# A change to a kernel

A Trainium2 kernel in raw Bass. Each change is traced through the code before it is run; then its result is given, and at the end why.

## The inputs

From the reference program:

~~~python
kernel_name = 'mk_gps_d2_gnn_r8_c6ac77'
~~~

The reference program's inputs, by name, type and shape:

~~~text
x: float32 [1250, 1024]
src: int32 [20000]
dst: int32 [20000]
edge_weight: float32 [20000]
L0_gnn_qmask: float32 [50, 60, 2]
L0_gnn_W1: float32 [1024, 512]
L0_gnn_b1: float32 [512]
L0_gnn_gate_w: float32 [4, 1024, 1]
L0_gnn_gate_b: float32 [4, 1]
L0_mix_Wq: float32 [1024, 1024]
L0_mix_bq: float32 [1024]
L0_mix_Wk: float32 [1024, 1024]
L0_mix_bk: float32 [1024]
L0_mix_Wv: float32 [1024, 1024]
L0_mix_bv: float32 [1024]
L0_mix_Wo: float32 [1024, 1024]
L0_mix_bo: float32 [1024]
L0_ffn_gate: float32 [1024, 8]
L0_ffn_experts_w1: float32 [8, 1024, 512]
L0_ffn_experts_w2: float32 [8, 512, 1024]
L0_ffn_experts_w3: float32 [8, 1024, 512]
L1_gnn_bias: float32 [1024]
L1_mix_q_w: float32 [1024, 1024]
L1_mix_q_b: float32 [1024]
L1_mix_k_w: float32 [1024, 1024]
L1_mix_k_b: float32 [1024]
L1_mix_v_w: float32 [1024, 1024]
L1_mix_v_b: float32 [1024]
L1_mix_o_w: float32 [1024, 1024]
L1_mix_o_b: float32 [1024]
L1_ffn_w_gate: int32 [384, 1024]
L1_ffn_w_up: int32 [384, 1024]
L1_ffn_w_down: int32 [1024, 384]
~~~

## The kernel

This version passes the check below. Parts that the changes do not touch are left out, as marked.

~~~python
from contextlib import contextmanager, ExitStack
import math
import numpy as np
import concourse.bass as bass
from concourse import mybir
F32, F32R, I32, U32, U16, BF16 = (mybir.dt.float32, mybir.dt.float32r, mybir.dt.int32, mybir.dt.uint32,
                                  mybir.dt.uint16, mybir.dt.bfloat16)
ALU = mybir.AluOpType
ACT = mybir.ActivationFunctionType
AX = mybir.AxisListType
P = 128
N = 1250
E = 20000
D = 1024
# ... lines 15 to 18 left out
NT = len(CUTS) - 1
TM = N
PITCH = -(-N // P) * P
TC = 10
# ... lines 23 to 25 left out
EP, EK = 125, 160
NBUCK = TC * TC
# ... lines 28 to 38 left out
        self.sem = sem
# ... lines 40 to 45 left out
class Phase:
# ... lines 47 to 58 left out
    def raises(self, n, order, each=1):
        return Signal(self.sem(n), order, each)
# ... lines 61 to 66 left out
    def sb(self, n, shape, d=F32):
        return self.ctx.enter_context(self.nc.sbuf_tensor(f"{self.tag}_{n}", shape, d))
    def banks(self, count):
        return [self.ctx.enter_context(self.nc.psum_tensor(f"{self.tag}_bank{i}", [P, 512], F32))
# ... lines 71 to 84 left out
class Ahead:
# ... lines 86 to 88 left out
    def load(self, e, w_dram, s):
        e.dma_start(self.raw[:, s], w_dram[self.units[s]]).then_inc(self.loaded[s].sem, 16)
class Weights:
    def __init__(self, raw, kept, scale=None):
        self.raw, self.hi, self.lo, self.scale = raw, kept[:, 0], kept[:, 1], scale
# ... lines 94 to 129 left out
def identity(e, t, consts):
    e.memset(t[:], 1.0).then_inc(consts.sem)
    e.wait_ge(*consts["one"])
    e.affine_select(out=t[:], in_=t[:], compare_op=ALU.is_equal, fill=0.0, base=0,
                    pattern=[[1, P]], channel_multiplier=-1).then_inc(consts.sem)
# ... lines 135 to 143 left out
class Norm:
    def __init__(self, p, chunks=range(TC), rows=rows_of, depth=2):
        self.rows, self.depth = rows, depth
# ... lines 147 to 150 left out
    def at(self, t, c):
        return t[0:self.rows(c), c % self.depth:c % self.depth + 1]
    def moments_of(self, e, x, c):
        r, b = self.rows(c), c % self.depth
        for h in range(2):
            e.bn_stats(self.moments[0:r, b, h], x[:, h * (D // 2):(h + 1) * (D // 2)])
        e.drain()
        e.bn_aggr(self.mean[0:r, b], flat(self.moments[0:r, b]))
        e.drain()
        e.tensor_scalar(self.at(self.ve, c), self.mean[0:r, b, 1:2], EPS, None, ALU.add)
        e.drain()
        e.reciprocal(self.at(self.rv, c), self.at(self.ve, c)).then_inc(self.inverse.sem)
# ... lines 163 to 165 left out
    def scale(self, e, out, x, c):
        y, z, ve = (self.at(t, c) for t in (self.y, self.z, self.ve))
        e.wait_ge(*self.rooted[c])
        e.scalar_tensor_tensor(z, y, ve, y, ALU.mult, ALU.mult)
        e.drain()
        e.tensor_scalar(z, z, -0.5, 1.5, ALU.mult, ALU.add)
        e.drain()
        e.tensor_tensor(y, y, z, ALU.mult)
        e.drain()
        return e.tensor_scalar(out, x, self.mean[0:self.rows(c), c % self.depth, 0:1], y, ALU.subtract, ALU.mult)
class Resident:
# ... lines 177 to 195 left out
    def load(self, e, w_dram, u):
        s = u % self.slots
        if u - self.slots >= self.made:
            e.wait_ge(*self.low[u - self.slots])
        e.dma_start(self.raw[:, s], w_dram[u]).then_inc(self.signals[s].sem, 16)
    def make_high(self, e, u):
        s = u % self.slots
        e.wait_ge(*self.loaded[u])
        e.activation(self.hi[u], self.raw[:, s], ACT.Copy).then_inc(self.high.sem)
# ... lines 205 to 214 left out
def sort_and_embed(nc, xh, xl, x_dram, w_dram, bias_dram, x1, res, dram, idx, pay, spill, raw, then, xa, kept, ps, room, place, lent, xb):
    RING, PB, HR, LR, QC, TR, SHIFT = 4, 12, 3, 4, 16, 4, 17
    NB = 102
# ... lines 218 to 222 left out
    assert all(v * OVER >> SHIFT == v // TP for v in range(N)) and EP < P and EK < 256 and EP < 256 and EK % QC == 0
    with Phase(nc, "em") as p:
        sb = p.sb
        C, U = range(TC), range(KC)
# ... lines 227 to 230 left out
        ld, consts = p.raises("ld", ["bias"], 16), p.raises("consts", ["one", "ident"])
        normed, turned, high, low = (p.raises(n_, C) for n_ in ("normed", "turned", "high", "low"))
        done, evicted, summed = (p.raises(n_, C) for n_ in ("done", "evicted", "summed"))
        PIECES, QS = range(NP), range(EK // QC)
        wide = lambda i: min(PB, NB - i * PB)
        groups = [(i, j) for i in PIECES for j in range(wide(i) // 3)]
        last = lambda i: (i, wide(i) // 3 - 1)
        e_in, sconsts = p.raises("e_in", ["src", "dst", "wgt"], 16), p.raises("sconsts", ["ones", "rows", "tri"])
        keyed, key_turned, keys_in_rows = (p.raises(n_, o) for n_, o in (
            ("keyed", ["key"]), ("key_turned", ["low", "high"]), ("keys_in_rows", ["key"])))
        keys_out = p.raises("keys_out", ["low", "high"], 16)
        keys_in = [p.raises(f"keys_in{b}", range(b, len(QS), TR), 16) for b in range(TR)]
        hot_done, picked, piece_summed = (p.raises(n_, PIECES) for n_ in ("hot_done", "picked", "piece_summed"))
        ranked, local = p.raises("ranked", groups), p.raises("local", groups)
        cnt_out = [p.raises(f"cnt_out{b}", range(b, NP, LR), 16) for b in range(LR)]
        cnt_in, offs = (p.raises(n_, [n_], 16) for n_ in ("cnt_in", "offs"))
        fill = p.raises("fill", range(8), 16)
        beyond, spread, based, shown, found, offset = (p.raises(n_, [n_]) for n_ in (
            "beyond", "spread", "based", "shown", "found", "offset"))
        hot_turned, gathered = p.raises("hot_turned", QS), p.raises("gathered", QS)
        first = Ahead(p, raw.rearrange("p s (h n) -> p (s h) n", n=NH), U, "first")
# ... lines 252 to 256 left out
        ident = sb("ident", [P, P])
        src, dst, wgt = sb("src", [EP, EK], I32), sb("dst", [EP, EK], I32), sb("wgt", [EP, EK])
        hs, hd = sb("hs", [EP, EK], I32), sb("hd", [EP, EK], I32)
        fs, fd, fhs, fhd = sb("fs", [EP, EK]), sb("fd", [EP, EK]), sb("fhs", [EP, EK]), sb("fhd", [EP, EK])
        key, keyb = sb("key", [EP, EK]), sb("keyb", [EP, EK], BF16)
        iob, bid, cid = sb("iob", [P, NB, 4], BF16), sb("bid", [P, 1]), sb("cid", [P, 2 * P], BF16)
        tri, ones, eye = sb("tri", [P, P], BF16), sb("ones", [P, P], BF16), sb("eye", [P, P], BF16)
        hot = room.take([EP, HR, PB, EK], BF16)
        own, lent = sb("loc", [EP + 1, LR - 1, PB, EK], BF16), lent[0:EP + 1].bitcast(BF16)
        loc = lambda i: own[:, i % LR] if i % LR < LR - 1 else lent.rearrange("p (b k) -> p b k", b=PB)
        hot_t = lambda q: raw.bitcast(BF16)[0:NBUCK, (q + 2) % TR, 0:QC * EP]
        rank, cnt, incl = room.take([EP, EK], F32), room.take([NBUCK, EK], BF16), sb("incl", [NBUCK, EK])
        bsi, bhi, blo = sb("bsi", [NBUCK, EK], I32), hs[0:NBUCK], hd[0:NBUCK]
        packs = sb("packs", [P, EK * 4], BF16)
        key_t, gm = packs[:, 0:2 * EP].rearrange("p (h n) -> p h n", n=EP), packs[0:NBUCK].rearrange("p (k f) -> p k f", f=4)
        tot, toti, nch, excl, past = (sb("tot", [NBUCK, 1]), sb("toti", [NBUCK, 1], I32), sb("nch", [NBUCK, 1], BF16),
                                      sb("excl", [NBUCK, 1]), sb("past", [NBUCK, 1]))
        ends = sb("ends", [NBUCK, 2 * P], BF16)
# ... lines 275 to 279 left out
        pos, ob, over, posi, lo7, hi7, idf, hif = fs, fd, wgt, src, hs, hd, fhs, fhd
        px = [two_banks(ps, 2 * b).rearrange("p (k n) -> p k n", n=P) for b in range(2)]
        py, pg = [ps[:, 4 + b] for b in range(2)], two_banks(ps, 6)
        got = pg[0:EP, 0:4 * EK].rearrange("p (k f) -> p k f", f=4)
        part = pg[0:EP, 512:512 + 3 * EK]
        pn = pg[:, 1000:1004]
# ... lines 286 to 289 left out
        def _(e):
            def load(c):
                if c >= RING:
                    e.wait_ge(*x_out[c % RING][c - RING])
                e.dma_start(slot(c)[0:rows_of(c)], x_dram[tokens(c)]).then_inc(x_in[c % RING].sem, 16)
            def load_hot(q):
# ... lines 296 to 307 stand in the diff
            load(3)
            e.wait_ge(*key_turned["high"])
            e.dma_start(dram["key_rows"][0:P], key_t[:, 0]).then_inc(keys_out.sem, 16)
            e.dma_start(dram["key_rows"][P:EK], key_t[0:EK - P, 1]).then_inc(keys_out.sem, 16)
            e.wait_ge(*sconsts["ones"])
            for s in range(8):
                e.dma_start(dram["slots"][:, s * NCH // 2:(s + 1) * NCH // 2], empty[:]).then_inc(fill.sem, 16)
            for c in C:
# ... lines 316 to 323 left out
                if c == 8:
                    e.wait_ge(*offset["offset"])
                    e.dma_start(dram["offs"], off[:]).then_inc(offs.sem, 16)
                if c == 8:
                    e.wait_ge(*gathered[6])
                    ahead.load(e, then, 0)
                if c == 9:
                    for s in (1, 2, 3):
                        e.wait_ge(*gathered[6 + s])
                        ahead.load(e, then, s)
# ... lines 334 to 337 left out
                for i in (2 * c, 2 * c + 1):
                    if i < NP:
                        e.wait_ge(*local[last(i)])
                        e.dma_start(dram["cnts"][i * PB:i * PB + wide(i)],
                                    loc(i)[EP:EP + 1, 0:wide(i)]).then_inc(cnt_out[i % LR].sem, 16)
                if c + RING < TC:
                    load(c + RING)
                if c == GROUPS_AT[-1]:
                    for i in range(NP - LR, NP):
                        e.wait_ge(*cnt_out[i % LR][i])
                    e.dma_start(cnt[:], dram["cnts"][0:NBUCK]).then_inc(cnt_in.sem, 16)
# ... lines 349 to 353 left out
        def _(e):
            identity(e, ident, consts)
            e.memset(tri[:], 1.0)
            e.memset(eye[:], 1.0)
            e.memset(ones[:], 1.0)
            e.memset(empty[:], -1.0).then_inc(sconsts.sem)
            e.wait_ge(*sconsts["ones"])
            e.iota(iob[:], [[1, NB], [0, 4]], base=0, channel_multiplier=0, allow_small_or_imprecise_dtypes=True)
            e.iota(bid[:], [[0, 1]], base=0, channel_multiplier=1, allow_small_or_imprecise_dtypes=True)
            e.iota(cid[:], [[1, 2 * P]], base=0, channel_multiplier=0,
                   allow_small_or_imprecise_dtypes=True).then_inc(sconsts.sem)
            e.affine_select(out=eye[:], in_=eye[:], compare_op=ALU.is_equal, fill=0.0, base=0,
                            pattern=[[1, P]], channel_multiplier=-1)
            e.affine_select(out=tri[:], in_=tri[:], compare_op=ALU.is_gt, fill=0.0, base=0,
                            pattern=[[1, P]], channel_multiplier=-1).then_inc(sconsts.sem)
        @block.tensor
        def _(e):
            def turn(c):
                r, b = rows_of(c), c % 2
                e.wait_ge(*normed[c])
                if c >= 2:
                    e.wait_ge(*low[c - 2])
                for k in U:
                    m = e.transpose(px[b][:, k, 0:r], xn[0:r, b, k * P:(k + 1) * P], ident[0:r, 0:r])
                m.then_inc(turned.sem)
            def count(m):
# ... lines 380 to 382 left out
                if m == 0:
                    e.wait_ge(*key_turned["high"])
                else:
                    e.wait_ge(*local[groups[m - 1]])
                e.matmul(pg[0:EP + 1, 0:3 * EK], tri[0:EP, 0:EP + 1], flat(hot[:, i % HR, 3 * j:3 * j + 3]),
                         start=True, stop=True).then_inc(ranked.sem)
            def add(m):
# ... lines 390 to 392 left out
                a = e.matmul(part, eye[0:EP, 0:EP], flat(loc(i)[0:EP, 3 * j:3 * j + 3]),
                             start=m == 0, stop=m == len(groups) - 1)
                if (i, j) == last(i):
                    a.then_inc(piece_summed.sem)
            def gather(q):
                e.wait_ge(*hot_turned[q])
                for k in range(QC):
# ... lines 400 to 413 stand in the diff
                if c >= 2:
                    e.wait_ge(*evicted[c - 2])
                for k in U:
                    if c == 0:
# ... lines 418 to 428 left out
                    if c == 6 and k == 5:
                        e.wait_ge(*beyond["beyond"])
                        e.matmul(pn[0:NBUCK, 0:1], tri[0:NBUCK, 0:NBUCK], nch[:], start=True, stop=True)
                        e.matmul(pn[:, 1:2], ones[0:NBUCK], nch[:], start=True, stop=True).then_inc(spread.sem)
                    if c == 6 and k == KC - 1:
                        e.wait_ge(*based["based"])
# ... lines 435 to 437 left out
                        gather(GATHER_AT[c][k - KC + 4])
                    if c == 7 and k == 0:
                        e.wait_ge(*shown["shown"])
                        for t in range(2):
# ... lines 442 to 448 stand in the diff
        @block.scalar
        def _(e):
            def split(c):
                r = rows_of(c)
                e.wait_ge(*turned[c])
                e.activation(xh[:, :, tokens(c)], px[c % 2][:, :, 0:r], ACT.Copy).then_inc(high.sem)
            def take(m):
                i, j = groups[m]
                e.wait_ge(*ranked[i, j])
                if j == 0 and i >= LR:
                    e.wait_ge(*piece_summed[i - LR])
                    e.wait_ge(*cnt_out[i % LR][i - LR])
# ... lines 461 to 473 stand in the diff
                    take(m)
                if c + 1 < TC:
                    split(c + 1)
                for m in mine[2:4]:
# ... lines 478 to 485 left out
        def _(e):
            d = e.drain
            def moments_of(c):
                e.wait_ge(*x_in[c % RING][c])
                n.moments_of(e, slot(c)[0:rows_of(c)], c)
            def scale(c):
                r = rows_of(c)
                if c >= 2:
                    e.wait_ge(*turned[c - 2])
                n.scale(e, xn[0:r, c % 2], slot(c)[0:r], c).then_inc(normed.sem)
# ... lines 496 to 500 left out
            def make_hot(i):
# ... lines 502 to 505 left out
                e.tensor_tensor(by4(hot[:, i % HR, 0:wide(i)]), by4(keyb[:].unsqueeze(1).broadcast_to([EP, wide(i), EK])),
                                iob[0:EP, b].unsqueeze(2).broadcast_to([EP, wide(i), EK // 4, 4]),
                                ALU.is_equal).then_inc(hot_done.sem)
            def pick(i):
                e.wait_ge(*local[last(i)])
                o = loc(i)[0:EP, 0:wide(i)]
                e.tensor_tensor(o, o, hot[:, i % HR, 0:wide(i)], ALU.mult).then_inc(picked.sem)
# ... lines 513 to 519 stand in the diff
            e.tensor_scalar(hs[:], fs[:], float(OVER), None, ALU.mult)
            e.tensor_scalar(hd[:], fd[:], float(OVER), None, ALU.mult)
            d()
            e.tensor_scalar(hs[:], hs[:], SHIFT, None, ALU.arith_shift_right)
            e.tensor_scalar(hd[:], hd[:], SHIFT, None, ALU.arith_shift_right)
            d()
            e.tensor_copy(fhs[:], hs[:])
# ... lines 527 to 536 stand in the diff
            e.wait_ge(*sconsts["rows"])
            make_hot(0)
            for u in range(2, 5):
                w.make_low(e, u)
            make_hot(1)
            for u in range(5, KC):
                w.make_low(e, u)
            moments_of(2)
            e.wait_ge(*ld["bias"])
            for c in C:
                r, b = rows_of(c), c % 2
                if c + 1 < TC:
                    split(c + 1)
                if c == 0:
# ... lines 551 to 565 stand in the diff
                    e.wait_ge(*cnt_in["cnt_in"])
                    e.tensor_tensor_scan(incl[:], cnt[:], cnt[:], 0.0, ALU.add, ALU.max)
                    d()
                    e.tensor_scalar(tot[:], incl[:, EK - 1:EK], float(HOME * P), 0.0, ALU.subtract, ALU.max)
# ... lines 570 to 577 left out
                    e.tensor_copy(nch[:], toti[:]).then_inc(beyond.sem)
                    e.tensor_copy(gm[:, :, 0], bhi[:])
                    e.tensor_copy(gm[:, :, 1], blo[:])
                if c == 7:
                    e.wait_ge(*found["found"])
                    e.tensor_copy(bk[:], pn[:, 2:4])
# ... lines 584 to 596 left out
                    e.tensor_scalar(bkb[:], sbf[:], float(TC), float(NBUCK - TC), ALU.is_ge, ALU.mult)
                    e.tensor_scalar(far[:], far[:], float(WB), float(WB * WB), ALU.is_ge, ALU.mult)
# ... lines 599 to 609 left out
                if c == 9:
# ... lines 611 to 615 left out
                    e.scalar_tensor_tensor(ob[:], key[:], -float(HOME * P), ob[:], ALU.mult, ALU.add)
                    d()
                    e.tensor_scalar(over[:], rank[:], float(HOME * P), None, ALU.is_ge)
                    e.scalar_tensor_tensor(pos[:], key[:], float(HOME * P), rank[:], ALU.mult, ALU.add)
# ... lines 620 to 635 left out
                    e.wait_ge(*x1_out[b][c - 2])
                if c == TC - 2:
                    e.wait_ge(*x_out[2][6])
                e.tensor_tensor(x1_of(c)[0:r], py[b][0:r], bias[0:r], ALU.add).then_inc(evicted.sem)
# ... lines 640 to 645 stand in the diff
                    pick(i)
                for i in range(2 * c + 3, min(2 * c + 5, NP)):
                    make_hot(i)
                if c == 7:
# ... lines 650 to 655 stand in the diff
        stored = x_out[0:2] + x1_out
        p.hand_on(*ahead.loaded, *stored, begun)
    return ahead, stored, begun
def project(nc, tag, at, xh, xl, w_dram, base, out, raw, first, more, at_stored, base_stored, then, then_scale, xr, kept, ps, ar):
    SLOTS, MADE, BEGUN = 4, 4, 4
    with Phase(nc, tag) as p:
        C, U, HALVES = range(TC), range(KC), [slice(0, D // 2), slice(D // 2, D)]
# ... lines 663 to 666 left out
        consts = p.raises("consts", ["one", "ident"])
# ... lines 668 to 676 left out
        ident = p.sb("ident", [P, P])
        px = [two_banks(ps, 2 * b).rearrange("p (k n) -> p k n", n=P) for b in range(2)]
        py = [two_banks(ps, 4 + 2 * b) for b in range(2)]
        block = p.block()
        @block.sync
        def _(e):
# ... lines 683 to 694 left out
            for c in C:
# ... lines 696 to 698 left out
                if c == 1:
                    e.wait_ge(*w.low[KC - 1])
                    for s in range(2):
                        ahead.load(e, then, s)
# ... lines 703 to 709 left out
        def _(e):
            identity(e, ident, consts)
        @block.tensor
        def _(e):
            def turn(c):
                r, b = rows_of(c), c % 2
                e.wait_ge(*normed[c])
                if c >= 2:
                    e.wait_ge(*low[c - 2])
                for k in U:
                    m = e.transpose(px[b][:, k, 0:r], xn[0:r, k * P:(k + 1) * P], ident[0:r, 0:r])
                m.then_inc(turned.sem)
            e.wait_ge(*consts["ident"])
            for c in C:
# ... lines 724 to 728 left out
                for k in U if c else U[BEGUN:]:
                    if c == 0 and k >= MADE:
                        e.wait_ge(*w.low[k])
                    if c and k == KC - 2:
                        turn(c - 1)
# ... lines 734 to 749 left out
        def _(e):
            def split_at(c):
                e.wait_ge(*at_in[c % 2][c])
                e.activation(xh[:, :, tokens(c)], ar[:, c % 2, :, 0:rows_of(c)], ACT.Copy).then_inc(at_high.sem)
            def split(c):
# ... lines 755 to 757 left out
                e.activation(xh[:, :, tokens(c)], px[c % 2][:, :, 0:r], ACT.Copy).then_inc(high.sem)
# ... lines 759 to 808 left out
def project_and_count(nc, tag, at, w_dram, bias_dram, res, dram, c16, first, more, at_stored, xr, halves, ps, ox, ar0):
    SLOTS, MADE, HB, HOT, PAIR = 4, 4, TC // 2, 3, 2
    UN = HB * HOME
    with Phase(nc, tag) as p:
        C, U, HALVES = range(TC), range(KC), [slice(0, D // 2), slice(D // 2, D)]
# ... lines 814 to 821 left out
        s_in, b_in, consts = p.raises("s_in", ["slots"], 16), p.raises("b_in", ["bias"], 16), p.raises("consts", ["iota"])
        at_high, at_low = (p.raises(n_, C[1:]) for n_ in ("at_high", "at_low"))
        based, done, summed = (p.raises(n_, C) for n_ in ("based", "done", "summed"))
# ... lines 825 to 842 left out
        py = [two_banks(ps, b) for b in (2, 0)]
# ... lines 844 to 846 left out
        turn = {g: n for n, g in enumerate(groups)}
# ... lines 848 to 856 left out
        def _(e):
# ... lines 858 to 865 left out
            e.dma_start(slots[:], dram["slots"].rearrange("p (c f) -> p c f", f=4)[:, 0:NST]).then_inc(s_in.sem, 16)
# ... lines 867 to 869 left out
            e.dma_start(bias[:], bias_dram.broadcast_to([P, D])).then_inc(b_in.sem, 16)
            for c in range(3):
                load_x(c)
            for c in C:
                if c + 2 < TC:
                    load_at(c + 2)
                if c < WB:
                    e.wait_ge(*added[last_weighed((c, 1))])
                    move(e, dram["wmat"][nodes(c)], wacc[:, c % 2], stored[c % 2].sem)
# ... lines 879 to 888 left out
        def _(e):
            e.iota(iot[:], [[1, P]], base=0, channel_multiplier=0,
                   allow_small_or_imprecise_dtypes=True).then_inc(consts.sem)
# ... lines 892 to 940 left out
        def _(e):
            def split_at(c):
# ... lines 943 to 946 left out
                e.activation(xh[c % 2][:, :, 0:r], ar[c % 2][:, :, 0:r], ACT.Copy).then_inc(at_high.sem)
            def make_real(g):
# ... lines 949 to 952 left out
                e.activation(hr[:, n % PAIR], hd[:, turn[g] % HOT, :, 0:TP], ACT.Copy).then_inc(cast.sem)
            def scale(g, from_, to):
                n = kept[g]
                for u in range(from_, to):
                    c = slot(g) + u
                    a = e.activation(ws[:, n % PAIR, u, 0], hs[:, turn[g] % HOT, u, 0:TP], ACT.Copy,
                                     scale=whi[:, c:c + 1].bitcast(F32))
                if to == UN:
                    a.then_inc(scaled.sem)
            def note(sub):
# ... lines 963 to 965 left out
                e.activation(c16[0:TP, h * HB + f:h * HB + f + nb, nodes(i)], pc[nth[sub] % 2][0:TP, 0:nb, 0:TP],
                             ACT.Copy).then_inc(noted.sem)
            w.make_high(e, 4)
            e.wait_ge(*s_in["slots"])
            for t, field in ((s4, 0), (d4, 1)):
                e.activation(t[:], slots[:, :, field].unsqueeze(2).broadcast_to([P, NST, 4]), ACT.Copy).then_inc(fours.sem)
# ... lines 972 to 991 left out
        def _(e):
# ... lines 993 to 1028 left out
            def rebase(c):
                t = xr[0:rows_of(c), c % 3]
                e.wait_ge(*x_in[c % 3][c])
                e.tensor_tensor(t, t, bias[0:rows_of(c)], ALU.add).then_inc(based.sem)
            def evict(c):
                t = xr[0:rows_of(c), c % 3]
                e.wait_ge(*based[c])
# ... lines 1036 to 1043 left out
            e.wait_ge(*consts["iota"])
# ... lines 1045 to 1074 left out
def graph_overflow(nc, dram, c16, spill):
# ... lines 1076 to 1078 left out
    with Phase(nc, "gb") as p:
        sb, ctx = p.sb, p.ctx
        ld, st = p.raises("ld", ["slots", "wmat", "offc", "offw"], 16), p.raises("st", ["wmat"], 16)
        consts, split, counts = p.raises("consts", ["iota", "zero"]), p.raises("split", ["wlo"]), p.raises("c16", ["c16"])
# ... lines 1083 to 1103 left out
        def turn(e, sem, value):
            e.wait_ge(sem, value)
            e.sem_inc(spare, 1)
        @block.sync
        def _(e):
            with some(e):
                e.dma_start(slots[:], dram["slots"].rearrange("p (c f) -> p c f", f=4)[:, NST:]).then_inc(ld.sem, 16)
# ... lines 1111 to 1118 left out
        def _(e):
            with some(e):
                e.iota(iot[:], [[1, P]], base=0, channel_multiplier=0,
                       allow_small_or_imprecise_dtypes=True).then_inc(consts.sem)
                e.memset(cacc[:, NBUCK * TP:], 0.0)
                e.memset(wacc[:, WB * WB * TP:], 0.0).then_inc(consts.sem)
# ... lines 1125 to 1157 left out
        def _(e):
            with some(e):
# ... lines 1160 to 1165 left out
                e.wait_ge(*consts["zero"])
                e.tensor_copy(cacc[:, 0:NBUCK * TP], counted)
                def hot(i, h):
                    for field, out, sem in ((0, hs, source[h]), (1, hd, target[h])):
                        t = slots[:, bass.ds(i * BODY + h * UN, UN), field]
                        e.tensor_tensor(out[:, h], t.unsqueeze(2).broadcast_to([P, UN, P]),
                                        iot[:].unsqueeze(1).broadcast_to([P, UN, P]), ALU.is_equal).then_inc(sem)
# ... lines 1173 to 1189 left out
                e.tensor_copy(counted, cacc[:, 0:NBUCK * TP]).then_inc(counts.sem)
def attention(nc, tag, xh, xl, at, w_dram, bq_dram, bkv_dram, softly, raw, first, then, xr, xr_free, kept, ps, begun, place, onto, beside=None, taken=(), room=None):
# ... lines 1192 to 1195 left out
    with Phase(nc, tag) as p:
        p.take(*first.loaded, *taken, begun)
        J, C, T = range(PAIRS // 2), range(TC), range(NT)
# ... lines 1199 to 1209 left out
        ld, consts = p.raises("ld", ["bq"], 16), p.raises("consts", [("mask", 0), ("mask", 1), "kv"])
# ... lines 1211 to 1258 left out
        def _(e):
            def load(u):
                n = nth[u]
                if n > SLOTS:
                    e.wait_ge(*low[line[n - SLOTS]])
                e.dma_start(raw[:, n % SLOTS], w_dram[u[0] * 3 + u[1]]).then_inc(loaded[n % SLOTS].sem, 16)
            def load_bias(j):
                e.dma_start(bkv[:], bkv_dram[j:j + 1].broadcast_to([P, 2 * W2])).then_inc(bld.sem, 16)
# ... lines 1267 to 1301 left out
        def _(e):
            for a in range(2):
                for b in range(2):
                    i = e.memset(mask[64 * a:64 * a + 64, 64 * b:64 * b + 64], 1.0 if a == b else 0.0)
                i.then_inc(consts.sem)
                e.wait_ge(*consts["mask", a])
            e.memset(mf[:], 0.0)
            e.memset(kv[:, 0, :, :, W2:KW].bitcast(F32), 1.0)
            e.memset(kv[:, 1, :, :, W2:KW].bitcast(F32), 0.0).then_inc(consts.sem)
# ... lines 1311 to 1313 left out
        def _(e):
# ... lines 1315 to 1349 left out
            def gather(j, c):
                r, s = rows_of(c), chunk_nth[j, c] % RING
                if c == 0:
                    e.wait_ge(*consts["kv"])
# ... lines 1354 to 1417 left out
        def _(e):
            def hi(u):
# ... lines 1420 to 1424 left out
                e.activation(held(0, u), raw[:, nth[u] % SLOTS], ACT.Copy).then_inc(high.sem)
# ... lines 1426 to 1436 left out
            def ask_high(q, t):
# ... lines 1438 to 1441 left out
                e.activation(qh[:, tile(t)], qf[:, tile(t)], ACT.Copy).then_inc(q_high.sem)
            def den(q, t):
                if softly:
# ... lines 1445 to 1448 left out
                    e.activation(dn[n % 2][:, 0:width(t)], num_den(q, t)[1], ACT.Copy, bias=1e-6).then_inc(den_raw.sem)
            def key(j, c):
# ... lines 1451 to 1462 left out
                e.activation(kv[0:r, 0, s, :, 0:W2], f, ACT.Copy).then_inc(kv_high.sem)
            def memory(j):
                e.wait_ge(*m_raw[j])
                e.activation(mh[:, :, 0:MW], mf[:, :, 0:MW], ACT.Copy).then_inc(m_high.sem)
# ... lines 1467 to 1470 left out
            def pairs_high():
                e.wait_ge(*pairs_in["pairs"])
                e.wait_ge(*q_done[B, 2])
                e.activation(oh[:, part], ar[:, part], ACT.Copy).then_inc(at_high.sem)
            def one_high(q):
                e.wait_ge(*at_out[q, 0])
                e.activation(oh[:, q], ats[:, 0:P], ACT.Copy).then_inc(at_high.sem)
# ... lines 1478 to 1541 left out
        def _(e):
# ... lines 1543 to 1571 left out
            def key(j, c):
# ... lines 1573 to 1615 left out
            e.wait_ge(*consts["kv"])
# ... lines 1617 to 1679 left out
EX = 8
TOP = 2
NTILE = (TOP * N + EX * (P - 1)) // P
SEATS = (TC + 1) * P
SPARE = NTILE - (TOP * N + P - 1) // P
HID = 512
# ... lines 1686 to 1688 left out
def graph_layer(nc, tag, g, cnt, dram, zero, seats, res, res_stored, rows, xn, gate_dram, gate, logits, given):
    HOPS, HALF, RING, LATE, JOINT = 4, TC // 2, 4, 2, 3
    HWID = (HALF * TP, HALF * TP)
    K, T = range(HOPS), range(TC)
    ABW = -(-HALF * TP // 4) * 2
    with Phase(nc, tag) as p:
# ... lines 1695 to 1697 left out
        ld, consts = p.raises("ld", ["gb", "gate"], 16), p.raises("consts", ["zero", "one", "ident", "clear", "tri"])
# ... lines 1699 to 1725 left out
        ident, ones = given["ident"], p.sb("ones", [P, P])
# ... lines 1727 to 1741 left out
        def _(e):
            for c in T[:HALF]:
                e.dma_start(g[:, c], dram["x1"][c * TP:c * TP + P]).then_inc(x1_first.sem, 16)
                if c == 0:
                    e.dma_start(flat(gw[:]), dram["gate_w"][0:1].broadcast_to([P, 2 * NH])).then_inc(gld.sem, 16)
            e.dma_start(gb[:], dram["gate_b"].broadcast_to([P, HOPS])).then_inc(ld.sem, 16)
            for c in T[HALF:-1]:
                e.dma_start(g[:, c], dram["x1"][c * TP:c * TP + P]).then_inc(x1s.sem, 16)
            move(e, g[:, TC - 1], dram["x1"][nodes(TC - 1)], x1_last.sem)
            e.wait_ge(*blank["zero"])
            for k in K:
                if k:
                    e.wait_ge(*diag_ready[k - 1, 1])
                    e.dma_start(flat(gw[:]), dram["gate_w"][k:k + 1].broadcast_to([P, 2 * NH])).then_inc(gld.sem, 16)
                if k == 1:
# ... lines 1757 to 1759 left out
                    for c in T[:2 * HALF - 2]:
                        move(e, rows[c], res[nodes(c)], x_in[c].sem)
# ... lines 1762 to 1764 left out
            for c in EARLY:
                e.wait_ge(*added[c])
                move(e, res[nodes(c)], rows[c], x_out[c].sem)
                if c == 2:
                    for f, l in ((0, TC - 2), (1, TC - 1)):
                        e.wait_ge(*x_out[f][f])
                        e.wait_ge(*scaled[f])
                        move(e, rows[l], res[nodes(l)], x_in[l].sem)
        @block.gpsimd
        def _(e):
            e.memset(ga[:], 0.0)
            e.memset(gs[:], 0.0).then_inc(consts.sem)
# ... lines 1777 to 1782 left out
            e.memset(xn, 0.0).then_inc(consts.sem)
            e.memset(given["before"][:, 0], 0.0)
            e.memset(given["ones"][:], 1.0)
            e.memset(given["tri"][:], 1.0).then_inc(consts.sem)
            e.wait_ge(*consts["tri"])
# ... lines 1788 to 1794 left out
        def _(e):
            e.wait_ge(*consts["ident"])
# ... lines 1797 to 1807 left out
            def turn(c):
                e.wait_ge(*scaled[c])
                if c:
                    e.wait_ge(*copied[c - 1])
                for u in range(KC):
                    m = e.transpose(bank[2 + u // 4][:, u % 4 * P:u % 4 * P + TP], xn[0:TP, c, u * P:(u + 1) * P],
                                    ident[0:TP, 0:TP])
                m.then_inc(turned.sem)
# ... lines 1816 to 1870 left out
        def _(e):
# ... lines 1872 to 1882 left out
            for k in K:
                for h in range(2):
                    for s in range(TC + 1):
                        if s < TC:
# ... lines 1887 to 1895 left out
                            if h == 0:
                                if (k, s) == (0, 0):
                                    e.wait_ge(*scales["dis"])
                                e.activation(gh[0:r, s], g[0:r, s], ACT.Copy, scale=dis[0:r, s:s + 1]).then_inc(g_high.sem)
                        if s >= 1:
# ... lines 1901 to 1906 left out
                            e.activation(ah[0:r, b, 0:HWID[h]], af[0:r, (c + 2 * h) % 4, 0:HWID[h]],
                                         ACT.Copy).then_inc(a_high.sem)
# ... lines 1909 to 1928 left out
        def _(e):
# ... lines 1930 to 1937 left out
            e.wait_ge(*consts["zero"])
# ... lines 1939 to 1951 left out
            def spread(o):
# ... lines 1953 to 1968 left out
            def moments_of(c):
                t = rows[c][0:TP, NH:D]
                e.wait_ge(*x_in[c][c])
                e.tensor_tensor(t, t, g[0:TP, c], ALU.add).then_inc(added.sem)
                e.drain()
                norm.moments_of(e, rows[c][0:TP], c)
            def scale(c):
                if c == 0:
                    e.wait_ge(*consts["clear"])
                norm.scale(e, xn[0:TP, c], rows[c][0:TP], c).then_inc(scaled.sem)
# ... lines 1979 to 2077 left out
def route(nc, tag, g, res, gate, logits, seats, seat, answer, share, plan, rows, early, x_in, w_dram, exraw, given, blank):
    with Phase(nc, tag) as p:
        C, U, H, M = range(TC), range(KC), TC - len(x_in), logits.shape[1]
# ... lines 2081 to 2098 left out
        io, step, before, tri, ones, ident = (given[n_] for n_ in ("io", "step", "before", "tri", "ones", "ident"))
        first, shift = p.sb("first", [TP, EX]), p.sb("shift", [TP, EX])
# ... lines 2101 to 2103 left out
        past, jump = p.sb("past", [TP, NTILE, EX]), p.sb("jump", [TP, NTILE, EX])
# ... lines 2105 to 2152 left out
        def _(e):
            def turn(c):
                b = c % 2
                if c >= H:
                    e.wait_ge(*normed[c])
                if c >= M + 2:
                    e.wait_ge(*copied[c - 2])
                for k in U:
                    m = e.transpose(px[b][:, k, 0:TP], xn(c)[0:TP, k * P:(k + 1) * P], ident[0:TP, 0:TP])
                m.then_inc(turned.sem)
# ... lines 2163 to 2199 left out
        def _(e):
            d = e.drain
            def moments_of(c):
                e.wait_ge(*x_in[c - H][c])
                t = rows[c][0:TP, NH:D]
                e.tensor_tensor(t, t, g[0:TP, c], ALU.add).then_inc(added.sem)
                d()
                n.moments_of(e, rows[c][0:TP], c)
            def scale(c):
                e.wait_ge(*cleared[c])
                n.scale(e, xn(c)[0:TP], rows[c][0:TP], c).then_inc(normed.sem)
# ... lines 2211 to 2314 left out
def experts(nc, tag, seats, served, w_dram, plan, raw, units_in, xr, xr_free, raw_, then):
    RING = 6
    STEPS = range(NTILE + 1)
    with Phase(nc, tag) as p:
        T = range(NTILE)
        UP, DOWN = range(KC), range(KC, UNITS)
        line = [(i, u) for s in STEPS for i, part in ((s, UP), (s - 1, DOWN)) for u in part if 0 <= i < NTILE]
        turn = {unit: n for n, unit in enumerate(line)}
# ... lines 2323 to 2330 left out
        consts = p.raises("consts", ["one", "ident"])
# ... lines 2332 to 2339 left out
        ident = p.sb("ident", [P, P])
        pg, pu, ph = (p.ctx.enter_context(nc.psum_tensor(f"{tag}_{n}", [P, HID], F32)) for n in ("pg", "pu", "ph"))
        px = p.ctx.enter_context(nc.psum_tensor(f"{tag}_px", [P, KC, P], F32))
        py = p.ctx.enter_context(nc.psum_tensor(f"{tag}_py", [P, 2, HID], F32))
# ... lines 2344 to 2347 left out
        def _(e):
# ... lines 2349 to 2357 left out
            def load(i, u):
                if i:
                    e.wait_ge(*low[i - 1, u])
                e.dma_start(raw[u], w_dram[bass.ds(units[i] + u, 1)].rearrange("a p n -> p (a n)"),
                            **(dict(cond=news[i] > 0) if i or u < FIRST else {})).then_inc(loaded[u].sem, 16)
# ... lines 2363 to 2510 left out
def serve(nc, tag, xh, xl, served, answer, share, w_dram, bias_dram, bias2_dram, res, raw, first, res_stored, then, xr, served_last, kept, ps, place):
    with Phase(nc, tag) as p:
        C, U = range(TC), range(KC)
        HALVES = [slice(0, D // 2), slice(D // 2, D)]
# ... lines 2515 to 2518 left out
        ld, consts = p.raises("ld", ["bias", "bias2"], 16), p.raises("consts", ["one", "ident"])
# ... lines 2520 to 2531 left out
        ident = p.sb("ident", [P, P])
        px = [two_banks(ps, 2 * b).rearrange("p (k n) -> p k n", n=P) for b in range(2)]
        py = [two_banks(ps, 4 + 2 * b) for b in range(2)]
        block = p.block()
        @block.sync
        def _(e):
            def load(c):
                if c >= 3:
                    e.wait_ge(*x_out[c % 3][c - 3])
                move(e, xr[:, c % 3], res[nodes(c)], x_in[c % 3].sem)
# ... lines 2542 to 2576 left out
        def _(e):
            def turn(c):
                r, b = TP, c % 2
                e.wait_ge(*normed[c])
                if c >= 2:
                    e.wait_ge(*low[c - 2])
                for k in U:
                    m = e.transpose(px[b][:, k, 0:r], xn[0:r, b, k * P:(k + 1) * P], ident[0:r, 0:r])
                m.then_inc(turned.sem)
# ... lines 2586 to 2642 left out
            def scale(c):
                r = TP
                if c >= 2:
                    e.wait_ge(*turned[c - 2])
                n.scale(e, xn[0:r, c % 2], xr[0:r, c % 3], c).then_inc(normed.sem)
# ... lines 2648 to 2684 left out
def gated_mlp(nc, tag, xh, xl, up_dram, down_dram, hc, dtype, scale, res, out, raw, first, res_stored, xr, kept, ps, begun):
    units = 2 * hc
    T, C, U = range(NT), range(TC), range(hc)
    HALVES = [slice(0, D // 2), slice(D // 2, D)]
    with Phase(nc, tag) as p:
# ... lines 2690 to 2712 left out
        def _(e):
            def load(c):
                if c >= 3:
                    e.wait_ge(*stored[c % 3][c - 3])
                e.dma_start(xr[0:rows_of(c), c % 3], res[tokens(c)]).then_inc(x_in[c % 3].sem, 16)
# ... lines 2718 to 2818 left out
def build(nc, io):
    SCALE = 1.0 / 127.0
    dram = lambda n, shape, d=F32: nc.dram_tensor("scratch_" + n, shape, d).ap()
# ... lines 2822 to 2831 left out
    with ExitStack() as ctx:
        sb = lambda n, shape, d=F32: nc.sbuf_tensor(n, shape, d)
        spill = ctx.enter_context(sb("spill", [P, 1], I32))
# ... lines 2835 to 2840 left out
        def halves(layer):
            with sb(f"kept{layer}", [P, 2, 4, D], F32R) as kept, \
                    nc.psum_tensor(f"ps{layer}", [P, 8, D // 2], F32) as ps:
# ... lines 2844 to 2848 left out
        with sb("counts", [P, TC, N], U16) as cnt:
# ... lines 2850 to 2864 left out
            with sb("g", [P, TC, NH]) as g, sb("exlast", [P, UNITS - FIRST, D]) as last, \
                    sb("gate", [P, KC, EX]) as gate, sb("logits", [TP, 3, EX]) as logits, \
                    ExitStack() as more:
                rows = [xr[:, 0], xr[:, 1], xr[:, 2], raw[:, 1], raw[:, 2], last[:, 5], last[:, 6], last[:, 7],
# ... lines 2869 to 2898 left out
def kernel(**a):
# ... lines 2900 to 2912 left out
    ins = dict(
        x=g("x"),
        src=g("src").reshape(EP, EK), dst=g("dst").reshape(EP, EK), edge_weight=g("edge_weight").reshape(EP, EK),
# ... lines 2916 to 2931 left out
    io = {n: nc.dram_tensor("in_" + n, v.shape, mybir.dt.from_np(v.dtype), kind="ExternalInput").ap()
          for n, v in ins.items()}
    io["out"] = nc.dram_tensor("out_y", (N, D), F32, kind="ExternalOutput").ap()
# ... lines 2935 to 2938 left out
~~~

## The check

Each version is built for the chip and then run in the instruction-level simulator with its race detector on. The run must end, and the outputs must be finite and agree with the reference within bounds. A version can fail by a data race, a semaphore race, a deadlock, NaN or inf, wrong values, a read of memory that it has not written, or a refusal by the build. The simulator fills memory that was never written with NaN and refuses most reads of bytes that still belong to an earlier tile.

## Change 1, to the kernel above

~~~diff
--- before.py
+++ after.py
@@ -296,12 +296,14 @@
                 if q >= TR:
                     e.wait_ge(*gathered[q - TR])
                 e.dma_start(hot_t(q), dram["keys"][q:q + 1].broadcast_to([NBUCK, QC * EP])).then_inc(keys_in[q % TR].sem, 16)
+            load(0)
+            load(1)
             e.dma_start(src[:], dram["src"]).then_inc(e_in.sem, 16)
             e.dma_start(dst[:], dram["dst"]).then_inc(e_in.sem, 16)
+            for u in U[:2]:
+                first.load(e, w_dram, u)
             e.dma_start(wgt[:], dram["edge_weight"]).then_inc(e_in.sem, 16)
-            load(0)
-            load(1)
-            for u in U:
+            for u in U[2:]:
                 first.load(e, w_dram, u)
             load(2)
             e.dma_start(bias[:], bias_dram.broadcast_to([P, NH])).then_inc(ld.sem, 16)
@@ -400,14 +402,14 @@
                     m = e.matmul(got[:, q * QC + k], hot_t(q)[:, k * EP:(k + 1) * EP], gm[:, q * QC + k],
                                  start=True, stop=True)
                 m.then_inc(gathered.sem)
+            e.wait_ge(*consts["ident"])
+            turn(0)
+            turn(1)
             e.wait_ge(*sconsts["tri"])
             e.wait_ge(*keyed["key"])
             e.matmul(pg[:, 0:EP], keyb[:, 0:P], eye[0:EP, 0:EP], start=True, stop=True)
             e.matmul(pg[0:EK - P, P:P + EP], keyb[:, P:EK], eye[0:EP, 0:EP], start=True,
                      stop=True).then_inc(keys_in_rows.sem)
-            e.wait_ge(*consts["ident"])
-            turn(0)
-            turn(1)
             for c in C:
                 r, b = rows_of(c), c % 2
                 e.wait_ge(*low[c])
@@ -442,7 +444,9 @@
                             f = e.matmul(pn[:, 2 + t:3 + t], ends[:, t * P:(t + 1) * P], ones[0:NBUCK, 0:1],
                                          start=True, stop=True)
                         f.then_inc(found.sem)
-                if c + 2 < TC:
+                    if c == 7 and k == 2:
+                        turn(c + 1)
+                if c + 2 < TC and c != 6:
                     turn(c + 2)
             e.wait_ge(*q_low["q"])
             query.begin(e, ps, xh, xl).then_inc(begun.sem)
@@ -461,13 +465,13 @@
                 e.activation(flat(loc(i)[:, 3 * j:3 * j + 3]), pg[0:EP + 1, 0:3 * EK], ACT.Copy).then_inc(local.sem)
             n.root(e, 0)
             n.root(e, 1)
-            e.wait_ge(*keys_in_rows["key"])
-            e.activation(key_t[:, 0], pg[:, 0:EP], ACT.Copy).then_inc(key_turned.sem)
-            e.activation(key_t[0:EK - P, 1], pg[0:EK - P, P:P + EP], ACT.Copy).then_inc(key_turned.sem)
             for u in U:
                 w.make_high(e, u)
                 if u == 1:
                     split(0)
+                    e.wait_ge(*keys_in_rows["key"])
+                    e.activation(key_t[:, 0], pg[:, 0:EP], ACT.Copy).then_inc(key_turned.sem)
+                    e.activation(key_t[0:EK - P, 1], pg[0:EK - P, P:P + EP], ACT.Copy).then_inc(key_turned.sem)
             for c in C:
                 mine = range(KC * c, min(KC * c + KC, len(groups))) if c in GROUPS_AT else ()
                 for m in mine[:2]:
@@ -513,7 +517,11 @@
             def turn_hot(q):
                 e.wait_ge(*keys_in[q % TR][q])
                 e.tensor_scalar(hot_t(q), hot_t(q), bid[0:NBUCK, 0:1], None, ALU.is_equal).then_inc(hot_turned.sem)
-            e.wait_ge(*e_in["wgt"])
+            moments_of(0)
+            moments_of(1)
+            scale(0)
+            scale(1)
+            e.wait_ge(*e_in["dst"])
             e.tensor_copy(fs[:], src[:])
             e.tensor_copy(fd[:], dst[:])
             d()
@@ -527,10 +535,6 @@
             e.tensor_copy(fhd[:], hd[:])
             d()
             e.scalar_tensor_tensor(keyb[:], fhd[:], float(TC), fhs[:], ALU.mult, ALU.add).then_inc(keyed.sem)
-            moments_of(0)
-            moments_of(1)
-            scale(0)
-            scale(1)
             w.make_low(e, 0)
             w.make_low(e, 1)
             split(0)
@@ -551,15 +555,6 @@
                     make_hot(2)
                 if c + 2 < TC:
                     scale(c + 2)
-                if c == 6:
-                    e.wait_ge(*spread["spread"])
-                    e.tensor_copy(excl[:], pn[0:NBUCK, 0:1])
-                    e.tensor_copy(spill[:], pn[:, 1:2])
-                    d()
-                    e.tensor_copy(gm[:, :, 2:4], excl[:].unsqueeze(2).broadcast_to([NBUCK, EK, 2])).then_inc(based.sem)
-                    e.tensor_tensor(past[:], excl[:], nch[:], ALU.add)
-                    d()
-                    e.tensor_scalar(ends[:], cid[0:NBUCK], past[:, 0:1], None, ALU.is_ge).then_inc(shown.sem)
                 if c == 5:
                     e.wait_ge(*piece_summed[NP - 1])
                     e.tensor_reduce(rank[:], part.rearrange("p (b k) -> p k b", b=3), AX.X, ALU.add)
@@ -640,6 +635,15 @@
                 e.drain()
                 t = slot(c)[0:r, 0:NH]
                 e.tensor_tensor(t, t, x1_of(c)[0:r], ALU.add).then_inc(summed.sem)
+                if c == 5:
+                    e.wait_ge(*spread["spread"])
+                    e.tensor_copy(excl[:], pn[0:NBUCK, 0:1])
+                    e.tensor_copy(spill[:], pn[:, 1:2])
+                    d()
+                    e.tensor_copy(gm[:, :, 2:4], excl[:].unsqueeze(2).broadcast_to([NBUCK, EK, 2])).then_inc(based.sem)
+                    e.tensor_tensor(past[:], excl[:], nch[:], ALU.add)
+                    d()
+                    e.tensor_scalar(ends[:], cid[0:NBUCK], past[:, 0:1], None, ALU.is_ge).then_inc(shown.sem)
                 if c + 3 < TC:
                     moments_of(c + 3)
                 for i in range(2 * c, min(2 * c + 2, NP)):
@@ -650,6 +654,7 @@
                     e.scalar_tensor_tensor(key[:], fhd[:], float(TC), fhs[:], ALU.mult, ALU.add)
                     e.scalar_tensor_tensor(pay[:, :, 0], fhs[:], -float(TP), fs[:], ALU.mult, ALU.add)
                     e.scalar_tensor_tensor(pay[:, :, 1], fhd[:], -float(TP), fd[:], ALU.mult, ALU.add)
+                    e.wait_ge(*e_in["wgt"])
                     e.tensor_copy(pay[:, :, 2], wgt[:])
                     e.memset(pay[:, :, 3], 0.0)
         assert [c % RING for c in (TC - 2, TC - 1)] == [0, 1] and 6 % RING == 2
~~~

### Trace

1. The hunks, in diff order.
 - Sync prologue: `load(0)`, `load(1)` move to the front. Two weight units go between the `dst` and `wgt` DMAs. Touches `x_in`, `e_in`, `first.loaded`, `raw`.
 - PE prologue: `turn(0)`, `turn(1)` go ahead of the key matmuls (`px` banks 0-3, `pg` banks 6-7).
 - PE loop: `turn(8)` moves from the end of c == 6 to c == 7, k == 2.
 - ScalarE prologue: the two `key_t` copies move after `split(0)`.
 - VectorE prologue: moments and scales of chunks 0 and 1 come first, and the wait becomes `e_in["dst"]`.
 - VectorE loop: the `spread` block moves from the head of c == 6 to after `summed` of c == 5.
 - VectorE c == 7 block: `e_in["wgt"]` is awaited before `wgt` is read.

2. Sync prologue. `load(c)` waits only when `c >= RING`, with RING = 4, so loads 0 and 1 pass at once. They raise `x_in[0]` and `x_in[1]` by 16 each, one DMA per semaphore. `Ahead.load` raises `loaded[s]`, one semaphore per unit. Units 0 and 1, then 2 onwards, keep the same slots and order. The queue contains no wait among these lines, so `src`, `dst` and `wgt` can all be in flight together.

3. PE prologue. Does `turn(0)` ahead of the keys close a cycle? `turn(0)` needs `normed[0]`, which VectorE raises in `scale(0)` after `rooted[0]`. ScalarE's `n.root(e, 0)` and `n.root(e, 1)` are its first lines and use VectorE's `inverse`, now raised by the first VectorE work. `normed[1]` follows likewise. After that PE waits `sconsts["tri"]`, from GpSimd without a dependency on PE, and `keyed["key"]`, which VectorE raises after the scales with no PE wait between them. The order is acyclic. The banks are disjoint: `px` uses 0-3, the keys use `pg` in 6-7.

4. ScalarE prologue. It runs roots, `make_high(0)`, `make_high(1)`, `split(0)` after `turned[0]`, then waits `keys_in_rows["key"]`. PE reaches that increment after `turn(1)` and `keyed`. VectorE could block the chain only before `keyed`, and there it needs `rooted` and `e_in` alone. Later VectorE needs `high[0]`, given before the key copies. Sync waits `key_turned["high"]` only after all eight first units and `load(3)`, so `make_high(0)` and `make_high(1)` do not depend on it. This closes. `count(0)` still waits `key_turned["high"]` before it overwrites `pg`.

5. PE loop, `turn(8)`. Does VectorE need `turned[8]` too early? PE now issues turns 2..7 at the ends of c = 0..5, nothing at c == 6, `turn(8)` inside c == 7 and `turn(9)` at its end. The `turned` order stays 0..9. `turn(8)` waits `normed[8]` (VectorE `scale(8)` at c == 6) and `low[6]` (VectorE `split(6)` at c == 5). VectorE's `split(8)` in c == 7 waits on ScalarE's high half, which waits `turned[8]`. Before k == 2 of c == 7, PE needs `low[7]` from VectorE's c == 6, `evicted[5]`, and `shown`, now raised at VectorE's c == 5. No printed link runs back to `split(8)`. The hidden `gather` and `turn_hot` placements cannot be judged.

6. The moved `spread` block. VectorE at the end of c == 5 waits `spread`. PE raises it at c == 6, k == 5, after `low[6]` (VectorE c == 5, `split(c + 1)`), `evicted[4]` and `beyond` (VectorE c == 5, earlier in the iteration). All of these precede the new wait on VectorE. `based` then releases PE at k == KC - 1 of c == 6. `excl` and `spill` read `pn` in bank 7 after `spread`, which sits on the last of the two `pn` matmuls. The Trainium skill says MATMULs complete in program order, so this increment covers both. Drains stand between `excl`, `past` and their readers as before. `nch` was written before `beyond`; two drained blocks come between it and the `past` add.

7. Late read of `wgt`. `e_in["wgt"]` is the third place in `["src", "dst", "wgt"]` with 16 each, hence 48. No further increment exists, so 48 means all three have landed. `over`, which is `wgt` under another name, is first written at c == 9, after the copy at c == 7. This closes.

8. Early read of `src` and `dst`. The declaration is `p.raises("e_in", ["src", "dst", "wgt"], 16)`: one semaphore, places 16, 32, 48. VectorE now does `e.wait_ge(*e_in["dst"])`, a wait for 32, then `e.tensor_copy(fs[:], src[:])` and `e.tensor_copy(fd[:], dst[:])`. Can 32 be reached other than by `src` and `dst` in full? The `wgt` DMA carries `.then_inc(e_in.sem, 16)` on the same semaphore. Between it and the `dst` DMA stand only two `first.load` calls, which issue without any wait, so nothing holds it back until VectorE's wait has been met.

9. Numbers for step 8. The Trainium skill, in its DMA page, says that on HWDGE the engine count k is the largest number up to 16 dividing both slowest dimensions, that the sequencer posts the other 16 - k at once, and that two DMAs in flight sharing a semaphore let a wait pass before the earlier data has landed. The tiles are [125, 160], so if carried in that shape k = 5 and 11 are posted at once per DMA. Three DMAs then give 33 before any byte is confirmed, already above 32. Even with k = 16, some `wgt` parts can stand in for missing `dst` parts.

10. Does another line order it? `moments_of(0)` waits `x_in[0]`, the scales wait `rooted`. Those concern x loads issued earlier and say nothing of `src`, `dst` or `wgt`. Time spent on moments is not an order. The DMA page also says completion is not FIFO per issuing engine. The old wait for 48 had only one way to be met; the wait for 32 has several: increments of `src`, `dst` and `wgt` in different mixtures.

11. Weighing. The moved turns, key copies and `spread` block close on the printed waits. The fault is the wait for 32 on a semaphore that a third unordered DMA also raises. It is structural, present on every schedule, and comes early in the phase. The unordered read of `src` and `dst` follows from it as a data race, but the ambiguous wait comes first. The forecast is a semaphore race at `e_in["dst"]`.

Verdict before the run: it fails with a semaphore race (chance of passing: 7 in 100).

### Result

The version failed with a semaphore race.

~~~text
SemaphoreRace: DVE (I-1073) waits for semaphore $121 em_e_in >= 32, which can be met by SP (I-54) (incremented it to 16), SP (I-55) (incremented it to 32) and also by SP (I-55) (incremented it to 32), SP (I-58) (incremented it to 48): on hardware the wait may pass after either.
~~~

## Trying a fix

Steps 8 to 10 found this. `em_e_in >= 32` on DVE (I-1073) is `e_in["dst"]`; SP I-54 and I-55 are the `src` and `dst` DMAs, and I-58, after two unit loads, is `wgt`. The repair must order I-58's increment after that wait. `key_turned["high"]` already gives SP that order, without another semaphore.

~~~diff
--- before.py
+++ after.py
@@ -303,5 +303,4 @@
             for u in U[:2]:
                 first.load(e, w_dram, u)
-            e.dma_start(wgt[:], dram["edge_weight"]).then_inc(e_in.sem, 16)
             for u in U[2:]:
                 first.load(e, w_dram, u)
@@ -312,4 +311,5 @@
             e.dma_start(dram["key_rows"][0:P], key_t[:, 0]).then_inc(keys_out.sem, 16)
             e.dma_start(dram["key_rows"][P:EK], key_t[0:EK - P, 1]).then_inc(keys_out.sem, 16)
+            e.dma_start(wgt[:], dram["edge_weight"]).then_inc(e_in.sem, 16)
             e.wait_ge(*sconsts["ones"])
             for s in range(8):
~~~

VectorE's wait for 32 precedes `keyed`, then PE's `keys_in_rows`, ScalarE's `key_turned`, and only then the `wgt` DMA, so 32 needs both `src` and `dst`. The count still ends at 48, awaited at c == 7 before `wgt` is read. No semaphore or memory is added. The main risks are an earlier hidden use of `wgt`, or a cycle through the hidden `gather` and `turn_hot` lines around the moved `turn(8)`, masked so far. Passing is likely. Chance of passing: 82 in 100.

The patched version failed with a data race.

~~~text
RaceCondition: Single-core race (core 0)
READ(em_keyb) without proper synchronization with prior op WRITE(em_keyb) which is DVE instruction #27, but this READ is only synchronized with DVE instructions through #26.
Prior Instruction I-1085 : DVE TensorScalarPtr out=[dt.bfloat16@em_keyb_set:[[160, 125], [1, 160]]] in=[dt.float32@em_fhd_set:[[160, 125], [1, 160]], 10, dt.float32@em_fhs_set:[[160, 125], [1, 160]]] op0=AluOpType.mult reverse0=False op1=AluOpType.add reverse1=False apply_transpose=False is_tensor_scalar_addr=False is_scalar_tensor_tensor=True is_tensor_tensor_scan=False negate_second_output=False  update:S[em_keyed]++1
[cut]
~~~

### A second try, on top of the first

The semaphore race is gone; a fault it hid now shows. DVE instruction #27, I-1085, writes `keyb`, and a READ is ordered only through #26. The cut hides the reader. PE's key matmuls wait `keyed["key"]`, so the likely reader is VectorE's own `make_hot(0)`, whose `tensor_tensor` takes `keyb[:]`. Before change 1, `moments_of(0)`, `moments_of(1)`, `scale(0)` and `scale(1)` stood between the two, and their `e.drain()` calls ordered them. The change moved those four calls ahead of the key work. Now only `make_low(0)`, `make_low(1)`, `split(0)` and the GpSimd wait `sconsts["rows"]` come after the write, and no drain is printed among them. The repair must supply completion of the `keyb` write before VectorE reads it. One `d()` directly before `make_hot(0)` does so, leaves `keyed` early for PE, and covers the later `make_hot` calls. `fhs` and `fhd` already have a `d()` behind them.

~~~diff
--- before.py
+++ after.py
@@ -540,4 +540,5 @@
             split(0)
             e.wait_ge(*sconsts["rows"])
+            d()
             make_hot(0)
             for u in range(2, 5):
~~~

The drain finishes instruction #27 before `make_hot(0)` issues, so its read of `keyb` and those of every later `make_hot` are ordered. It waits on VectorE's own earlier work alone, so it can close no cycle, and it changes no count or memory. What remains is a further hidden fault: another order that the moved moments, `turn(8)` or the `spread` block used to supply. The c == 5 and c == 7 parts are only partly printed, so some doubt stays. Chance of passing: 83 in 100.

The patched version passed the check.

The pass confirms that moving `wgt` and adding one `d()` close both reported faults in the simulator; the patched version was not run on a chip. It cures them with more order than needed: `wgt` now waits for the key chain, giving up its overlap with `src` and `dst`. The first try's "must order I-58's increment after that wait" is too strong: on the same semaphore it would also do to order that increment after those of `src` and `dst`, which the wait counts, and so would a separate semaphore for `wgt`. That `make_hot(0)` was the reader was inferred with `make_low` and `split` unprinted.

## Why change 1 failed

The deciding rule for the first fault is in its message, and the Trainium skill's DMA page states the same: an intermediate count shared by DMAs in flight does not tell whose bytes have landed. In the earlier kernel the wait was for 48, which needs all three DMAs in full.

The second fault is a VectorE read of its own result. The check does not count a later VectorE read as ordered after an earlier VectorE write without a drain or a wait. The VectorE page says that the pipeline flush after each operation is no data-visibility fence. Before the change, the drains inside the moments and scales of chunks 0 and 1 supplied that order for `keyb`. Whether a chip would read `keyb` stale is open: where the stale read was measured, one VectorE operation in between removed it, and the bodies of `make_low` and `split`, which stand in between here, are not printed.

The first fault could harm a chip too: the DMA page reports stale reads when two DMAs in flight share a semaphore. `fs[:]` and `fd[:]` could then be copied from stale `src` or `dst`.

The trace in hindsight. The forecast was right, for the real cause. Steps 8 to 10 decided it. The numbers recount: 125 has 5 as its largest divisor up to 16, so 16 - 5 = 11 and three DMAs give 33, above 32; that k rests on the shape being carried as [125, 160]. Step 4 is slightly wrong in saying that VectorE needs `rooted` and `e_in` alone before `keyed`: `moments_of(0)` and `moments_of(1)` also wait for `x_in`, which does no harm, since those loads wait for nothing.

The trace also missed what the moved moments and scales took away: their drains stood between the write of `keyb` and its read in `make_hot(0)`. The second run shows that this was a fault of its own, hidden by the first.

Step 5 left the `gather` and `turn_hot` placements open, and step 7 took the first write of `over` from the printed c == 9 lines while neighbouring lines are left out. The patched version shows that the moved turns, key copies and `spread` block do not fail in the simulator with the two mends in place. It tested none of them alone and settles nothing about the chip.

To carry over. When a wait is lowered from the total of a DMA semaphore to a partial count, check every DMA that raises the semaphore and that the wait does not count. Its increment is safe if it is ordered after the wait, or after the increments that the wait counts. If it is ordered after neither, the partial count does not tell which transfers have landed. When a block of work is moved away, check also which reads and writes its drains stood between.
